# Start-up re-plan: both leading token groups' K/V projected from resident weight slabs parked in the wo area, with staged wo loads and a two-deep mu buffer

A Trainium2 kernel in raw Bass for eight cores, reviewed for correctness before it was run.

## The reference

~~~python
import numpy as np
import jax
import jax.numpy as jnp
def _softmax(x, axis=-1):
    return jax.nn.softmax(x, axis=axis)
def _gelu(x):
    return jax.nn.gelu(x, approximate=True)
def _silu(x):
    return jax.nn.silu(x)
def _sigmoid(x):
    return jax.nn.sigmoid(x)
def _layernorm(x, axis=-1, eps=1e-5):
    m = jnp.mean(x, axis=axis, keepdims=True)
    v = jnp.var(x, axis=axis, keepdims=True)
    return (x - m) / jnp.sqrt(v + eps)
def _scatter_add(tgt, idx, src, axis=0):
    return tgt.at[idx].add(src)
def _segment_sum(src, seg, n):
    return jax.ops.segment_sum(src, seg, n)
kernel_name = 'mk_seq_postln_d1_jaxref_2048_c16edf'
def setup_inputs(seed: int = 0):
    np.random.seed(seed)
    _w = jnp.asarray
    def _L0_attn_setup():
        import jax, jax.numpy as jnp
        import numpy as np
        N_HEAD = 16
        N_KV_HEAD = 4
        WINDOW = 256
        ROPE_BASE = 10000.0
        def _rotate_half(x):
            h = x.shape[-1] // 2
            return jnp.concatenate([-x[..., h:], x[..., :h]], axis=-1)
        def _rope_cos_sin(T, D):
            inv_freq = 1.0 / ROPE_BASE ** (jnp.arange(0, D, 2, dtype=jnp.float32) / D)
            t = jnp.arange(T, dtype=jnp.float32)
            freqs = t[:, None] * inv_freq[None, :]
            emb = jnp.concatenate([freqs, freqs], axis=-1)
            return (jnp.cos(emb)[None, None], jnp.sin(emb)[None, None])
        def _masks(T, w):
            tq = jnp.arange(T)
            tk = jnp.arange(T)
            causal = tk[None, :] <= tq[:, None]
            i_blk = tq // w * w
            k_start = jnp.maximum(0, i_blk - w // 2)
            upper = tq - (i_blk - k_start)
            local = (tk[None, :] >= k_start[:, None]) & (tk[None, :] <= upper[:, None])
            return (causal, local)
        key = jax.random.key(seed)
        k0, k1, k2, k3, k4 = jax.random.split(key, 5)
        B, T, C = (1, 2048, 2048)
        D = C // N_HEAD
        s = 0.02
        return {'x': jax.random.normal(k0, (B, T, C), dtype=jnp.float32), 'wq': jax.random.normal(k1, (C, N_HEAD * D), dtype=jnp.float32) * s, 'wk': jax.random.normal(k2, (C, N_KV_HEAD * D), dtype=jnp.float32) * s, 'wv': jax.random.normal(k3, (C, N_KV_HEAD * D), dtype=jnp.float32) * s, 'wo': jax.random.normal(k4, (C, C), dtype=jnp.float32) * s}
    _L0_attn_in = _L0_attn_setup()
    def _L0_ffn_setup():
        import jax, jax.numpy as jnp
        import numpy as np
        LN_EPS = 1e-05
        L2_EPS = 1e-12
        def _l2norm(v, axis):
            n = jnp.sqrt(jnp.sum(v * v, axis=axis, keepdims=True))
            return v / jnp.maximum(n, L2_EPS)
        key = jax.random.key(seed)
        ks = jax.random.split(key, 4)
        B, N, D, E, S, H = (8, 2048, 2048, 16, 128, 512)
        x = jax.random.normal(ks[0], (B, N, D), dtype=jnp.float32)
        mu = jax.random.normal(ks[1], (D, E, S), dtype=jnp.float32) / np.sqrt(D)
        W1 = jax.random.normal(ks[2], (E, D, H), dtype=jnp.float32) * np.sqrt(2.0 / D)
        W2 = jax.random.normal(ks[3], (E, H, D), dtype=jnp.float32) * np.sqrt(2.0 / (H + D))
        return {'x': x, 'gamma': jnp.ones((D,), jnp.float32), 'beta': jnp.zeros((D,), jnp.float32), 'mu': mu, 'scale': jnp.ones((1,), jnp.float32), 'W1': W1, 'b1': jnp.zeros((E, H), jnp.float32), 'W2': W2, 'b2': jnp.zeros((E, D), jnp.float32)}
    _L0_ffn_in = _L0_ffn_setup()
    _d = {
        "L0_attn_x": _L0_attn_in["x"],
        "L0_attn_wq": _L0_attn_in["wq"],
        "L0_attn_wk": _L0_attn_in["wk"],
        "L0_attn_wv": _L0_attn_in["wv"],
        "L0_attn_wo": _L0_attn_in["wo"],
        "L0_ffn_gamma": _L0_ffn_in["gamma"],
        "L0_ffn_beta": _L0_ffn_in["beta"],
        "L0_ffn_mu": _L0_ffn_in["mu"],
        "L0_ffn_scale": _L0_ffn_in["scale"],
        "L0_ffn_W1": _L0_ffn_in["W1"],
        "L0_ffn_b1": _L0_ffn_in["b1"],
        "L0_ffn_W2": _L0_ffn_in["W2"],
        "L0_ffn_b2": _L0_ffn_in["b2"],
    }
    _x0 = _d["L0_attn_x"]
    _d["L0_attn_x"] = jax.random.normal(jax.random.fold_in(jax.random.key(seed), 1), (16, 2048, 2048), dtype=_x0.dtype)
    del _x0
    return _d
def reference(L0_attn_x, L0_attn_wq, L0_attn_wk, L0_attn_wv, L0_attn_wo, L0_ffn_gamma, L0_ffn_beta, L0_ffn_mu, L0_ffn_scale, L0_ffn_W1, L0_ffn_b1, L0_ffn_W2, L0_ffn_b2):
    def _L0_attn_ref(x, wq, wk, wv, wo):
        import jax, jax.numpy as jnp
        import numpy as np
        N_HEAD = 16
        N_KV_HEAD = 4
        WINDOW = 256
        ROPE_BASE = 10000.0
        def _rotate_half(x):
            h = x.shape[-1] // 2
            return jnp.concatenate([-x[..., h:], x[..., :h]], axis=-1)
        def _rope_cos_sin(T, D):
            inv_freq = 1.0 / ROPE_BASE ** (jnp.arange(0, D, 2, dtype=jnp.float32) / D)
            t = jnp.arange(T, dtype=jnp.float32)
            freqs = t[:, None] * inv_freq[None, :]
            emb = jnp.concatenate([freqs, freqs], axis=-1)
            return (jnp.cos(emb)[None, None], jnp.sin(emb)[None, None])
        def _masks(T, w):
            tq = jnp.arange(T)
            tk = jnp.arange(T)
            causal = tk[None, :] <= tq[:, None]
            i_blk = tq // w * w
            k_start = jnp.maximum(0, i_blk - w // 2)
            upper = tq - (i_blk - k_start)
            local = (tk[None, :] >= k_start[:, None]) & (tk[None, :] <= upper[:, None])
            return (causal, local)
        B, T, C = x.shape
        D = C // N_HEAD
        g = N_HEAD // N_KV_HEAD
        q = (x @ wq).reshape(B, T, N_HEAD, D)
        k = (x @ wk).reshape(B, T, N_KV_HEAD, D)
        v = (x @ wv).reshape(B, T, N_KV_HEAD, D)
        k = jnp.repeat(k, g, axis=2)
        v = jnp.repeat(v, g, axis=2)
        q = q.transpose(0, 2, 1, 3)
        k = k.transpose(0, 2, 1, 3)
        v = v.transpose(0, 2, 1, 3)
        cos, sin = _rope_cos_sin(T, D)
        q = q * cos + _rotate_half(q) * sin
        k = k * cos + _rotate_half(k) * sin
        scale = 1.0 / jnp.sqrt(jnp.asarray(D, dtype=q.dtype))
        scores = jnp.einsum('bhqd,bhkd->bhqk', q, k) * scale
        causal, local = _masks(T, WINDOW)
        neg = jnp.finfo(scores.dtype).min
        p_g = jax.nn.softmax(jnp.where(causal, scores, neg), axis=-1)
        p_l = jax.nn.softmax(jnp.where(local, scores, neg), axis=-1)
        out_g = jnp.einsum('bhqk,bhkd->bhqd', p_g, v)
        out_l = jnp.einsum('bhqk,bhkd->bhqd', p_l, v)
        out = 0.5 * (out_g + out_l)
        out = out.transpose(0, 2, 1, 3).reshape(B, T, C)
        return out @ wo
    def _L0_ffn_ref(x, gamma, beta, mu, scale, W1, b1, W2, b2):
        import jax, jax.numpy as jnp
        import numpy as np
        LN_EPS = 1e-05
        L2_EPS = 1e-12
        def _l2norm(v, axis):
            n = jnp.sqrt(jnp.sum(v * v, axis=axis, keepdims=True))
            return v / jnp.maximum(n, L2_EPS)
        B, N, D = x.shape
        _, E, S = mu.shape
        mean = jnp.mean(x, axis=-1, keepdims=True)
        var = jnp.mean(jnp.square(x - mean), axis=-1, keepdims=True)
        x_ln = (x - mean) / jnp.sqrt(var + LN_EPS) * gamma + beta
        x_n = _l2norm(x_ln, -1) * scale
        mu_n = _l2norm(mu, 0)
        logits = jnp.einsum('bnd,des->bnes', x_n, mu_n)
        dispatch = jax.nn.softmax(logits, axis=1)
        combine = jax.nn.softmax(logits.reshape(B, N, E * S), axis=-1)
        slot_in = jnp.einsum('bnd,bnes->besd', x_ln, dispatch)
        h = jax.nn.gelu(jnp.einsum('besd,edh->besh', slot_in, W1) + b1[None, :, None, :], approximate=False)
        slot_out = jnp.einsum('besh,ehd->besd', h, W2) + b2[None, :, None, :]
        out = jnp.einsum('bsd,bns->bnd', slot_out.reshape(B, E * S, D), combine)
        return out
    x = L0_attn_x
    x = _layernorm(x + _L0_attn_ref(x, L0_attn_wq, L0_attn_wk, L0_attn_wv, L0_attn_wo), axis=-1)
    x = _layernorm(x + _L0_ffn_ref(x, L0_ffn_gamma, L0_ffn_beta, L0_ffn_mu, L0_ffn_scale, L0_ffn_W1, L0_ffn_b1, L0_ffn_W2, L0_ffn_b2), axis=-1)
    return x
~~~

## The kernel before

This version passed the check below.

Parts that the change does not touch are left out, as marked.

~~~python
import numpy as np
import ml_dtypes
import contextlib
import concourse.bass as bass
import concourse.mybir as mybir
from concourse.bass_utils import run_bass_kernel_spmd
F32 = mybir.dt.float32
BF16 = mybir.dt.bfloat16
F16 = mybir.dt.float16
U8 = mybir.dt.uint8
AF = mybir.ActivationFunctionType
ALU = mybir.AluOpType
AX = mybir.AxisListType
BF = ml_dtypes.bfloat16
T = 2048
C = 2048
NH = 16
NKV = 4
NE = 16
HH = 512
NCH = 16
NELEM = 2
NSLAB = 24
LN_EPS = 1e-5
KB = 1024
ENGINES = ("sync", "tensor", "scalar", "vector", "gpsimd")
OWN = {"tensor": "T", "scalar": "S", "vector": "V", "gpsimd": "G"}
# ... lines 28 to 43 left out
class Prog:
    def __init__(self):
        self.queue = {e: [] for e in ENGINES}
        self.count = {}
        self.passed = {}
    def wait(self, eng, toks):
        for t in toks:
            if t is None:
# ... lines 52 to 56 left out
            if self.passed.get((eng, sem), 0) < val:
                self.passed[eng, sem] = val
                self.queue[eng].append((None, sem, val))
    def op(self, eng, fn, *toks, sem=None, by=1):
        self.wait(eng, toks)
        if sem is None:
            self.queue[eng].append((fn, None, 0))
# ... lines 64 to 66 left out
        return (sem, self.count[sem])
    def pe(self, fn, *toks, inc=False):
        return self.op("tensor", fn, *toks, sem="T" if inc else None)
    def act(self, fn, *toks):
        return self.op("scalar", fn, *toks, sem="S")
    def dve(self, fn, *toks):
        return self.op("vector", fn, *toks, sem="V")
    def pool(self, fn, *toks):
        before = self.last("gpsimd") if "G" in self.count else None
        return self.op("gpsimd", fn, *toks, before, sem="G")
    def dma(self, eng, sem, out, in_, *toks):
        return self.op(eng, lambda e, o=out, i=in_: e.dma_start(out=o, in_=i), *toks,
                       sem=sem, by=16)
    def last(self, eng):
        return (OWN[eng], self.count[OWN[eng]])
    def replay(self, name, e, sems):
        for fn, sem, n in self.queue[name]:
            if fn is None:
                e.wait_ge(sems[sem], n)
            else:
                inst = fn(e)
                if sem is not None:
                    inst.then_inc(sems[sem], n)
def build_program():
    nc = bass.Bass("TRN2", target_bir_lowering=False, dynamic_dma_scratch_size=8192)
    def dram(name, shape, dt, kind):
        return nc.dram_tensor(name, shape, dt, kind=kind).ap()
    IN, MID = "ExternalInput", "Internal"
    d_x = dram("x", [NELEM, T, C], F32, IN)
    d_xT = dram("xT_r", [NELEM * 4, 4, 128, 2048], F32, IN)
    d_qkv = dram("wqkv_r", [NSLAB, 128, 2048], F32, IN)
    d_wo = dram("wo", [C, C], F32, IN)
    d_mu = dram("mu_r", [NE, 128, 2048], F32, IN)
    d_mut = dram("mu_t", [NE * 4, 128, 512], F32, IN)
    d_w1 = dram("W1_r", [NE, 4, 128, 2048], F32, IN)
    d_w2 = dram("W2_r", [NE, 4, 128, 2048], F32, IN)
    d_b1 = dram("b1_r", [128, NE * 4], F32, IN)
    d_b2 = dram("b2", [NE, C], F32, IN)
    d_gam = dram("gamma", [1, C], F32, IN)
    d_bet = dram("beta", [1, C], F32, IN)
    d_scale = dram("scale", [1, 1], F32, IN)
    d_cs = dram("cs", [2, 128, T], F16, IN)
    d_tri = dram("tri", [128, 128], BF16, IN)
    d_id = dram("ident", [128, 128], BF16, IN)
    d_out = dram("out", [NELEM, T, C], F32, "ExternalOutput")
    d_x1 = dram("x1sp", [NELEM, T, C], F32, MID)
    d_xln = dram("xlnsp", [NELEM, T, C], BF16, MID)
    d_et = dram("etsp", [NCH, 128, 2048], BF16, MID)
    d_qkvc = dram("wqkv_c", [NSLAB, 128, 2048], BF16, MID)
    d_muc = dram("mu_c", [NE, 128, 2048], BF16, MID)
    d_inv = dram("inv_c", [NE, 128], F32, MID)
# ... lines 118 to 120 left out
    with st:
        E = st.enter_context
        TOTAL = 220992
        AR = E(nc.sbuf_tensor("AR", [128, TOTAL], U8)).ap()
        def v(off, dtype, cols):
            esz = {F32: 4, BF16: 2, F16: 2}[dtype]
            assert off % 4 == 0 and off + cols * esz <= TOTAL, (off, cols)
            return AR[:, off:off + cols * esz].bitcast(dtype)
        WO, XT, RING, RP, QB = 0, 65536, 81920, 94208, 102400
        KT, VA, OT, LOC = 120832, 137216, 153856, 170240
        Y, XL, GAM, EB, CONST = 174336, 190720, 194816, 203008, 218880
        wo = [v(WO + h * 4096, BF16, 2048) for h in range(NH)]
        xT = v(XT, BF16, 8192)
        ring = [v(o, BF16, 2048) for o in (RING, RING + 4096, RING + 8192, XL)]
        cosv = v(RP, F16, 512)
        sinv = v(RP + 1024, F16, 512)
        qraw = [v(RP + 2048 + i * 2048, F32, 512) for i in range(2)]
        t2v = [v(RP + 6144 + i * 1024, BF16, 512) for i in range(2)]
        qb = [v(QB + i * 1024, BF16, 512) for i in range(18)]
        kT = [v(KT + i * 4096, BF16, 2048) for i in range(NKV)]
        vaug = v(VA, BF16, 8320).rearrange("p (t k d) -> p t k d", t=16, k=4)
        oT = [v(OT + i * 8192, BF16, 4096).rearrange("p (a h d) -> p a h d", a=2, h=16)
              for i in range(2)]
        loc = [v(LOC + i * 512, BF16, 256).rearrange("p (a c) -> p a c", a=2) for i in range(2)]
        gpv = [v(LOC + 1024 + i * 512, F32, 128) for i in range(2)]
        osv = [v(LOC + 2048 + i * 1024, BF16, 512) for i in range(2)]
        yv = [v(Y + i * 8192, F32, 2048) for i in range(2)]
        xlb = [v(Y + i * 8192, BF16, 2048) for i in range(2)]
        gamv = v(GAM, BF16, 2048)
        betv = v(GAM + 4096, BF16, 2048)
        mut = [v(EB + 7936 + i * 2048, F32, 512) for i in range(3)]
        invb = v(XL, F32, 1024)
        ident = v(CONST, BF16, 128)
        tri = v(CONST + 256, BF16, 128)
        tri2 = tri.unsqueeze(1).broadcast_to([128, 2, 128])
        b1v = v(CONST + 512, F32, 64)
        ss = [v(CONST + 768 + i * 128, F32, 16) for i in range(2)]
        st6 = v(CONST + 1024, F32, 24)
        st6b = v(CONST + 1120, F32, 24)
        mv = v(CONST + 1216, F32, 2)
        pw = v(CONST + 1224, F32, 2)
        rs = v(CONST + 1232, F32, 2)
        nb = v(CONST + 1240, F32, 1)
# ... lines 164 to 172 left out
        csum = v(CONST + 1664, F32, 16)
        ssm = v(CONST + 1728, F32, 64)
        rtmp = v(CONST + 1984, F32, 16)
        mhalf16 = v(CONST + 2048, F32, 16)
        RE, RMU, RXL, MISC = 0, 65536, 131072, 196608
# ... lines 178 to 182 left out
        siT = [v(RMU + 40960 + i * 8192, BF16, 4096).rearrange("p (c s) -> p c s", c=16)
               for i in range(3)]
        rx = [v(RXL + n * 4096, BF16, 2048) for n in range(NCH)]
        xlnT = [v(212992, BF16, 2048), v(208896, BF16, 2048)]
        etst = v(204800, BF16, 2048)
# ... lines 188 to 192 left out
        sc = [E(nc.psum_tensor(f"sc{i}", [128, 1024], F32)).ap() for i in range(2)]
        ob = [E(nc.psum_tensor(f"ob{i}", [128, 512], F32)).ap() for i in range(2)]
        pr = [E(nc.psum_tensor(f"pr{i}", [128, 512], F32)).ap() for i in range(2)]
# ... lines 196 to 198 left out
        def after(n, fn):
            later.append((clock[0] + n, len(later), fn))
        def tick():
            clock[0] += 1
            due = [x for x in later if x[0] <= clock[0]]
# ... lines 204 to 206 left out
        def flush():
            while later:
                tick()
        tc0 = [p.dma("sync", "D_const", ident, d_id), p.dma("sync", "D_const", tri, d_tri),
               p.dma("sync", "D_const", b1v, d_b1),
               p.dma("sync", "D_const", scol, d_scale.partition_broadcast(128))][-1]
        p.dve(lambda e: e.memset(mhalf, -0.5))
        p.dve(lambda e: e.memset(mhalf16, -0.5))
        t_vone = p.dve(lambda e: e.memset(vaug[:, :, :, 128:129], 2.0))
        t_neg = p.dve(lambda e: e.tensor_scalar(out=tmp1, in0=scol, scalar1=-1.0, scalar2=None,
                                                op0=ALU.mult), tc0)
        t_const = p.dve(lambda e: e.tensor_tensor(out=negS, in0=scol, in1=tmp1, op=ALU.min), t_neg)
        p.wait("scalar", [t_const])
        p.wait("tensor", [t_const, tc0])
        p.wait("gpsimd", [t_const, tc0])
        pr_free = [None, None]
        sc_free = [None, None]
        ob_free = [None, None]
        recent = [1]
        held = [None]
        def take_pr(hold=False):
            i = 1 - (recent[0] if held[0] is None else held[0])
            if hold:
                assert held[0] is None
                held[0] = i
            return i
        def give_pr(i, t):
            pr_free[i] = t
            recent[0] = i
        t_xq = [None] * 4
        t_cs = [None]
        t_slab = {}
        t_ring_pe = [None] * 4
        t_ring_st = [None] * 4
        t_cache = {}
        t_xT_pe = [None]
        t_rope = [None]
        t_t2 = [None, None]
        t_kT = {}
        t_v = {}
        t_q = {}
        t_q_pe = [None] * 18
        t_qraw = [None, None]
        rn_q = [0]
        q_made = set()
        s_made = set()
        def load_xT(G, i):
            t_xq[i] = p.dma("gpsimd", f"D_xT{i}", xT[:, i * 2048:(i + 1) * 2048], d_xT[G, i],
                            t_xT_pe[0])
        def load_cs(G):
            g = G % 4
            p.dma("sync", "D_cs", cosv, d_cs[0][:, g * 512:(g + 1) * 512], t_rope[0])
            t_cs[0] = p.dma("sync", "D_cs", sinv, d_cs[1][:, g * 512:(g + 1) * 512], t_rope[0])
        kvs, qs = list(range(8)), list(range(8, NSLAB))
        slab_seq = [s for G in range(8) for s in (qs + kvs if G == 4 else kvs + qs)]
        used = [0]
        def load_slab(k):
            if k >= len(slab_seq):
                return
            s, i = slab_seq[k], k % 4
            if k < NSLAB:
                t = p.dma("gpsimd", f"D_ringc{i}", ring[i], d_qkv[s], t_ring_pe[i], t_ring_st[i])
                t_ring_st[i] = p.dma("sync", f"D_cst{i}", d_qkvc[s], ring[i], t)
                t_cache[s] = t_ring_st[i]
            else:
                t = p.dma("sync", f"D_ring{i}", ring[i], d_qkvc[s], t_ring_pe[i], t_ring_st[i],
                          t_cache[s])
            t_slab[k] = t
        def rope(b, tm, dst, done, *toks):
            i = rn_q[0] % 2
            rn_q[0] += 1
            ta = p.act(lambda e, b=b, i=i: e.activation(out=qraw[i], in_=pr[b], func=AF.Copy),
                       tm, t_qraw[i])
            give_pr(b, ta)
            tok = {}
            def products():
                tok[1] = p.dve(lambda e: e.tensor_tensor(out=dst, in0=qraw[i], in1=cosv,
                                                         op=ALU.mult), ta, t_cs[0], *toks)
                p.pool(lambda e: e.tensor_tensor(out=t2v[i][0:64, :], in0=qraw[i][64:128, :],
                                                 in1=sinv[64:128, :], op=ALU.mult),
                       ta, t_cs[0], t_t2[i])
                tok[2] = p.pool(lambda e: e.tensor_tensor(out=t2v[i][64:128, :],
                                                          in0=qraw[i][0:64, :],
                                                          in1=sinv[0:64, :], op=ALU.mult))
                t_qraw[i] = t_rope[0] = [tok[1], tok[2]]
            def total():
                t_t2[i] = p.dve(lambda e: e.tensor_tensor(out=dst, in0=dst, in1=t2v[i], op=ALU.add),
                                tok[1], tok[2])
                done(t_t2[i])
            after(1, products)
            after(6, total)
        def qk_item(G, s):
            k = used[0]
            used[0] += 1
            assert slab_seq[k] == s
            b = take_pr(hold=True)
            w = ring[k % 4]
            tm = None
            for c in range(NCH):
                tm = p.pe(lambda e, b=b, c=c, w=w: e.matmul(
                    out=pr[b], lhsT=w[:, c * 128:(c + 1) * 128],
                    rhs=xT[:, c * 512:(c + 1) * 512], start=c == 0, stop=c == NCH - 1),
                    t_slab[k], t_xq[c // 4], pr_free[b], inc=c == NCH - 1)
                if c % 4 == 3 and c < 15:
                    yield 1.05
            t_ring_pe[k % 4] = tm
            held[0] = None
            load_slab(k + 4)
            t_xT_pe[0] = tm
            g = G % 4
            if s < 4:
                def made(t):
                    t_kT[G, s] = t
                rope(b, tm, kT[s][:, g * 512:(g + 1) * 512], made, t_att[0])
            else:
                h = s - 8
                sl = (G * 16 + h) % 18
                def made(t):
                    t_q[G, h] = t
                    q_made.add((G, h))
                rope(b, tm, qb[sl], made, t_q_pe[sl])
            yield 1.05
        def v_item(G, kv):
            k = used[0]
            used[0] += 1
            assert slab_seq[k] == 4 + kv
            b = take_pr(hold=True)
            w = ring[k % 4]
            tm = None
            for a in range(4):
                for c in range(NCH):
                    tm = p.pe(lambda e, b=b, c=c, w=w, a=a: e.matmul(
                        out=pr[b][:, a * 128:(a + 1) * 128],
                        lhsT=xT[:, c * 512 + a * 128:c * 512 + (a + 1) * 128],
                        rhs=w[:, c * 128:(c + 1) * 128], start=c == 0, stop=c == NCH - 1),
                        t_slab[k], t_xq[c // 4], pr_free[b], inc=a == 3 and c == NCH - 1)
                if a < 3:
                    yield 1.05
            t_ring_pe[k % 4] = tm
            held[0] = None
            load_slab(k + 4)
            t_xT_pe[0] = tm
            g = G % 4
            t = p.act(lambda e, b=b, g=g, kv=kv: e.activation(
                out=vaug[:, g * 4:g * 4 + 4, kv, 0:128],
                in_=pr[b].rearrange("p (t d) -> p t d", t=4), func=AF.Copy), tm, t_att[0])
            give_pr(b, t)
            t_v[G, kv] = t
            yield 1.05
        def q_item(G, h):
            yield from qk_item(G, 8 + h)
        t_wo = [None]
        t_oT = {}
        t_oT_pe = [None, None]
        t_y_free = [None, None]
        t_gb = [None]
        t_xl_st = [None]
        t_xl = {}
        t_x1 = {}
        t_yx = {}
        def load_y(i, nt):
            el, n = i // 8, (i % 8) * 2 + nt
            t_yx[i, nt] = p.dma("sync", f"D_y{nt}", yv[nt], d_x[el, n * 128:(n + 1) * 128, :],
                                t_y_free[nt])
        def ln_stats(t_st, s6):
# ... lines 372 to 374 left out
            t = p.dve(lambda e: e.reciprocal(out=tmp1, in_=pw[:, 0:1]), t)
            return p.dve(lambda e: e.tensor_scalar(out=pw[:, 1:2], in0=mv[:, 1:2], scalar1=tmp1,
                                                   scalar2=LN_EPS, op0=ALU.mult, op1=ALU.add), t)
        def ln_pow(t):
            return p.pool(lambda e: e.tensor_tensor(out=rs, in0=pw, in1=mhalf, op=ALU.pow), t)
        def ln_bias(t):
            return p.dve(lambda e: e.tensor_scalar(out=nb, in0=mv[:, 0:1], scalar1=rs[:, 0:1],
                                                   scalar2=-1.0, op0=ALU.mult, op1=ALU.mult), t)
        def out_item(i, nt, dg):
            b = take_pr(hold=True)
            tm = None
            for h in range(NH):
                tm = p.pe(lambda e, b=b, h=h, dg=dg, nt=nt, i=i: e.matmul(
                    out=pr[b], lhsT=oT[i % 2][:, nt, h, :],
                    rhs=wo[h][:, dg * 512:(dg + 1) * 512], start=h == 0, stop=h == NH - 1),
                    t_wo[0], t_oT[i, h // 2], pr_free[b], inc=h == NH - 1)
                if h % 4 == 3 and h < 15:
                    yield 1.05
            t_oT_pe[i % 2] = tm
# ... lines 394 to 402 left out
        def ln1(i, nt, t6):
            el, n = i // 8, (i % 8) * 2 + nt
            y = yv[nt]
            xl = xlb[nt]
            tok = {}
            tok["w"] = ln_stats(t6, st6)
            def power():
                tok["p"] = ln_pow(tok["w"])
            def bias():
                tok["b"] = ln_bias(tok["p"])
            def apply():
                tx = p.act(lambda e: e.activation(out=y, in_=y, func=AF.Identity, bias=nb,
# ... lines 415 to 425 left out
            def stats():
                t_ss[el] = tok["m"] = p.act(lambda e: e.activation(
                    out=y[:, 1024:2048].bitcast(BF16), in_=xl, func=AF.Square,
                    accum_out=ss[el][:, n:n + 1]), tok["x"])
            def store():
                t_xl_st[0] = p.dma("sync", "D_xlst", d_xln[el, n * 128:(n + 1) * 128, :], xl,
                                   tok["x"])
# ... lines 433 to 446 left out
        def att_window(i):
            el, w = i // 8, i % 8
            G = i // 2
# ... lines 450 to 503 left out
            def pv_end(h, q):
# ... lines 505 to 532 left out
                if w == 0:
                    t = p.dve(lambda e, q=q, r=r: e.reciprocal(out=r[:, 0:1], in_=ob[q][:, 128:129]),
                              tm)
                    t = p.dve(lambda e, q=q, r=r, blk=blk: e.tensor_scalar(
                        out=blk, in0=ob[q][:, 0:128], scalar1=r[:, 0:1], scalar2=2.0,
                        op0=ALU.mult, op1=ALU.mult), t, wt)
                else:
                    t = p.dve(lambda e, q=q, r=r: e.reciprocal(out=r, in_=ob[q][:, 128:385:256]), tm)
                    t = p.dve(lambda e, q=q, r=r: e.tensor_scalar(
                        out=gpv[q], in0=ob[q][:, 0:128], scalar1=r[:, 0:1], scalar2=None,
                        op0=ALU.mult), t)
                    t = p.dve(lambda e, q=q, r=r, blk=blk: e.scalar_tensor_tensor(
                        out=blk, in0=ob[q][:, 256:384], scalar=r[:, 1:2], in1=gpv[q],
                        op0=ALU.mult, op1=ALU.add), t, wt)
                ob_free[q] = t
                t_blk[h, q] = t
            def turn(pair):
# ... lines 550 to 553 left out
                for x in range(4):
                    tm = p.pe(lambda e, pb=pb, src=src, x=x: e.transpose(
                        pb[:, x * 128:(x + 1) * 128], src[:, x * 128:(x + 1) * 128], ident),
                        t_blk[pair * 2, 0], t_blk[pair * 2, 1], t_blk[pair * 2 + 1, 0],
                        t_blk[pair * 2 + 1, 1], pr_free[b], inc=x == 3)
                t_os_pe[pair % 2] = tm
                ta = p.act(lambda e, pb=pb, pair=pair, i=i: e.activation(
                    out=oT[i % 2][:, :, pair * 2:pair * 2 + 2, :],
                    in_=pb[:, 0:512].rearrange("p (a h d) -> p a h d", a=2, h=2), func=AF.Copy),
                    tm, t_oT_pe[i % 2])
                give_pr(b, ta)
                t_oT[i, pair] = ta
            t_blk = {}
            c_s = [0.131 * 4 if x < nch - 1 else 0.131 * (ncol - 1024 * x) / 256 for x in range(nch)]
            c_p = [0.067 * (2 * w + 2), 0.067 * (2 * w + 4)]
            for h in range(NH + 1):
                if h < NH:
                    want_q(G, h)
                    scores(h, 0)
                    yield c_s[0]
                if h > 0:
                    pv(h - 1, 0)
                    yield c_p[0]
                for ch in range(1, (nch + 1) // 2 if h < NH else 0):
                    scores(h, ch)
                    yield c_s[ch]
                if h > 0:
                    pv(h - 1, 1)
                    pv_end(h - 1, 0)
                    yield c_p[1]
                for ch in range(max(1, (nch + 1) // 2), nch if h < NH else 0):
                    scores(h, ch)
                    yield c_s[ch]
                if h > 0:
                    pv_end(h - 1, 1)
                    yield 0.2
                if h >= 4 and h % 2 == 0:
                    turn((h - 4) // 2)
                    yield 0.3
            turn(7)
            yield 0.3
        scn = [0]
        t_mu_in = {}
        t_mu_sq = [None] * 3
        t_mu_all = {}
        t_inv = [None]
        mu_left = [0]
        def load_mut(j):
            if j < NE * 4:
                t_mu_in[j] = p.dma("sync", f"D_mut{j % 3}", mut[j % 3], d_mut[j], t_mu_sq[j % 3],
                                   t_eb_all[0])
        def mu_item(j):
            def square():
                t_mu_sq[j % 3] = p.act(lambda e: e.activation(
                    out=mut[j % 3], in_=mut[j % 3], func=AF.Square, accum_out=ssm[:, j:j + 1]),
                    t_mu_in[j])
            def more():
                mu_left[0] -= 1
                if j + 3 != MU_HALF and j + 3 != MU_HALF + 1 and j + 3 != MU_HALF + 2:
                    load_mut(j + 3)
            mu_left[0] += 1
            after(1, square)
            after(5, more)
        def mu_norms():
            t = p.dve(lambda e: e.tensor_reduce(out=rtmp, in_=ssm.rearrange("p (e q) -> p e q", q=4),
                                                axis=AX.X, op=ALU.add), t_mu_sq)
            t = p.dve(lambda e: e.tensor_scalar(out=rtmp, in0=rtmp, scalar1=1e-24, scalar2=None,
                                                op0=ALU.max), t)
            tok = {}
            def power():
                tok[0] = p.pool(lambda e: e.tensor_tensor(out=rtmp, in0=rtmp, in1=mhalf16,
                                                          op=ALU.pow), t)
            def store():
                t_inv[0] = p.op("sync", lambda e: e.dma_start(
                    out=d_inv.rearrange("e s -> s e"), in_=rtmp, allow_slow_non_contiguous=True),
                    tok[0], sem="D_inv", by=16)
            after(3, power)
            after(10, store)
        def scale_mu(k):
            e_ = (k + 9) % NE
            i = k if k < 7 else e_
            x = slab[i]
            def load():
                t_mu_in["s", k] = p.dma("gpsimd", f"D_mus{i}", x, d_mu[e_], t_mu_free[0],
                                        t_mu_all.get(9 + i) if k >= 7 else None)
            def scale():
                t_mu_use[k] = p.dve(lambda e: e.tensor_tensor(
                    out=x.rearrange("p (c s) -> p c s", c=16),
                    in0=x.rearrange("p (c s) -> p c s", c=16),
                    in1=invb[:, k % 8 * 128:(k % 8 + 1) * 128].unsqueeze(1).broadcast_to(
                        [128, 16, 128]), op=ALU.mult), t_mu_in["s", k], t_invb[k // 8])
            def store():
                t_mu_all[e_] = p.dma("sync", f"D_must{i}", d_muc[e_], x, t_mu_use[k])
            return load, scale, store
        t_mu_free = [None]
        t_mu_use = {}
        t_invb = [None, None]
        def load_inv(b):
            for k in range(b * 8, b * 8 + 8):
                e_ = (k + 9) % NE
                t_invb[b] = p.dma("sync", "D_invb", invb[:, k % 8 * 128:(k % 8 + 1) * 128],
                                  d_inv[e_:e_ + 1, :].partition_broadcast(128), t_inv[0],
                                  t_mu_free[0], t_mu_use.get(b * 8 - 1))
        def scale_all():
            t_mu_free[0] = [*t_ring_pe, t_rope[0], t_q[7, 15], t_xT_pe[0]]
            steps = [scale_mu(k) for k in range(NE)]
            load_inv(0)
            for k in range(7):
                after(1 + k, steps[k][0])
            for k in range(NE):
                if k >= 7:
                    after(GAP * (k - 7) + 30, steps[k][0])
                after(GAP * k + 20 + (40 if k >= 8 else 0), steps[k][1])
                after(GAP * k + 25 + (40 if k >= 8 else 0), steps[k][2])
            after(GAP * 7 + 25, lambda: load_inv(1))
        GAP = 14
        for x in range(4):
            load_xT(0, x)
            if x == 0:
                load_slab(0)
        load_cs(0)
        load_slab(1)
        load_slab(2)
        load_slab(3)
        for it in [qk_item(0, 0), qk_item(0, 1), qk_item(0, 2), qk_item(0, 3),
                   v_item(0, 0), v_item(0, 1), v_item(0, 2), v_item(0, 3),
                   q_item(0, 0), q_item(0, 1)]:
            for _ in it:
                tick()
        load_y(0, 0)
        load_y(0, 1)
        t_w12 = []
        def precast(j):
            e_ = j // 2
            src, dst = ((d_w1, d_w1c), (d_w2, d_w2c))[j % 2]
            t_w12.append(p.dma("gpsimd", "D_pre", dst[e_], src[e_]))
        def items_of(i):
            left = MU_AT.get(i, 0)
            for n, it in enumerate(plain_items(i)):
                if left and n % 2:
                    left -= 1
                    yield ("m",)
                yield it
            assert not left
        def plain_items(i):
            G = i // 2
            out = [("o", i - 1, nt, dg) for nt in range(2) for dg in range(4)] if i else []
            if i == 0:
                yield from [("q", 0, h) for h in range(2, 16)]
            if i % 2 == 0 and G < 7:
                if i == 0:
                    yield ("x", 1)
                    yield ("wo",)
                kv = []
                if G != 3:
                    kv = [("k", G + 1, s) for s in range(4)] + [("v", G + 1, s) for s in range(4)]
                kv += [("q", G + 1, 0), ("q", G + 1, 1)]
                if i == 8:
                    out = []
                yield from out[0:2]
                for n in range(2, 8):
                    yield from out[n:n + 1]
                    yield from kv[n - 2:n - 1]
                yield from kv[6:]
            elif G < 7:
                qs = [("q", G + 1, h) for h in range(2, 16)]
                for n in range(14):
                    if n < 8:
                        yield out[n]
                    yield qs[n]
                if G < 6 and G != 3:
                    yield ("x", G + 2)
            else:
                yield from out
        MU_AT = {1: 11, 2: 9, 3: 11, 8: 5, 9: 11, 10: 9, 11: 8}
        mu_next = [0]
        MU_HALF = sum(n for i, n in MU_AT.items() if i < 8)
        pre_at = {i: [] for i in range(16)}
        for j in range(32):
            pre_at[2 + j * 12 // 32].append(j)
        att = [None]
        proj = [None]
        spent = [0.0, 0.0]
        def step_att():
            c = next(att[0], None)
            if c is None:
                att[0] = None
                return
            spent[0] += c
            tick()
        def step_proj():
            c = next(proj[0], None)
            if c is None:
                proj[0] = None
                return
            spent[1] += c
            tick()
        def want_q(G, h):
            while (G, h) not in q_made:
                if proj[0] is None:
                    tick()
                else:
                    step_proj()
        def proj_stream(i):
            for it in items_of(i):
                kind = it[0]
                if kind == "q":
                    _, G, h = it
                    if G > 0 and h >= 2:
                        while (2 * G - 1, h - 2) not in s_made:
                            step_att()
                    yield from q_item(G, h)
                elif kind == "k":
                    yield from qk_item(it[1], it[2])
                elif kind == "v":
                    yield from v_item(it[1], it[2])
                elif kind == "o":
                    yield from out_item(it[1], it[2], it[3])
                elif kind == "m":
                    mu_item(mu_next[0])
                    mu_next[0] += 1
                elif kind == "wo":
                    for h in range(NH):
                        t_wo[0] = p.dma("gpsimd", "D_wo", wo[h], d_wo[h * 128:(h + 1) * 128, :])
                    p.dma("gpsimd", "D_gb", gamv, d_gam.partition_broadcast(128))
                    t_gb[0] = p.dma("gpsimd", "D_gb", betv, d_bet.partition_broadcast(128))
                else:
                    for x in range(4):
                        load_xT(it[1], x)
                    load_cs(it[1])
        for i in range(16):
            w = i % 8
            c_att = 16 * (0.131 * (2 * w + 1.5) + 0.067 * (4 * w + 6) + 0.15)
            n_it = len(list(items_of(i)))
            c_proj = 4.2 * n_it * (2.0 if i == 15 else 1.0)
            if i in (min(MU_AT), 8):
                for j in range(3):
                    load_mut((0 if i < 8 else MU_HALF) + j)
            if i == max(MU_AT) + 1:
                mu_norms()
            if i == 14:
                scale_all()
            pre = list(pre_at[i])
            if i == 8:
                first = [qk_item(4, s) for s in range(4)] + [v_item(4, kv) for kv in range(4)]
                outs = [out_item(7, nt, dg) for nt in range(2) for dg in range(4)]
                for it in [x for two in zip(first, outs) for x in two]:
                    for _ in it:
                        tick()
                for x in range(4):
                    load_xT(5, x)
                load_cs(5)
            att[0] = att_window(i)
            proj[0] = proj_stream(i)
            spent[:] = [0.0, 0.0]
            step_att()
            while att[0] is not None or proj[0] is not None:
                fa = spent[0] / c_att if att[0] is not None else 9e9
                fp = spent[1] / c_proj if proj[0] is not None else 9e9
                if pre and min(fa, fp) >= 1 - len(pre) / (len(pre_at[i]) + 0.5):
                    precast(pre.pop(0))
                if fa <= fp:
                    step_att()
                else:
                    step_proj()
            for j in pre:
                precast(j)
        t_att_end = [t_att[0], p.last("gpsimd"), p.last("scalar"), p.last("vector")]
        t_proj_end = [*t_ring_pe, t_rope[0], t_q[7, 15]]
        sl_tok = {}
        def load_mu_slab(j, *toks):
            sl_tok[j] = p.dma("sync", f"D_sl{j}", slab[j], d_muc[j], t_mu_all[j], *toks)
        rx_tok = {}
        def load_xln(el, n, *toks):
            rx_tok[n] = p.dma("sync", f"D_rx{n}", rx[n], d_xln[el, n * 128:(n + 1) * 128, :],
                              t_xl[el, n], *toks)
        def make_rn(el):
            r = rn[el]
            t = p.dve(lambda e: e.tensor_scalar(out=rtmp, in0=ss[el], scalar1=1e-24, scalar2=None,
                                                op0=ALU.max), t_ss[el])
            t = p.pool(lambda e: e.tensor_tensor(out=r, in0=rtmp, in1=mhalf16, op=ALU.pow), t)
            return p.dve(lambda e: e.tensor_scalar(out=r, in0=r, scalar1=scol, scalar2=None,
                                                   op0=ALU.mult), t)
        assert len(t_mu_all) == NE
        for j in range(9):
            sl_tok[j] = t_mu_use[7 + j]
# ... lines 840 to 847 left out
        def turn_x(el, n, hf):
            pb = ob[hf].bitcast(BF16)
            tm = None
            for c in range(8):
                o = (hf * 8 + c) * 128
                tm = p.pe(lambda e, pb=pb, c=c, o=o, src=rx[n]: e.transpose(
                    pb[:, c * 128:(c + 1) * 128], src[:, o:o + 128], ident),
                    rx_tok[n], ob_free[hf], inc=c == 7)
            t = p.dve(lambda e, pb=pb, n=n, hf=hf: e.tensor_copy(
                out=xlnT[n % 2][:, hf * 1024:(hf + 1) * 1024], in_=pb), tm, t_xT_free[n % 2])
            ob_free[hf] = t
            t_xT2.setdefault((el, n), []).append(t)
        for nt in range(2):
            for dg in range(4):
                for _ in out_item(15, nt, dg):
                    tick()
            if nt == 0:
                turn_x(0, 0, 0)
# ... lines 866 to 869 left out
        def first_phase_done():
            assert not later
            t_a_end = [t_out_pe, t_xl_st[0], t_x1[1, 14], t_x1[1, 15], t_ss[1],
                       p.last("scalar"), p.last("vector"), p.last("gpsimd")]
            t_rn[1] = make_rn(1)
            for n in range(10, NCH):
                load_xln(0, n, t_a_end)
            return t_a_end
        t_w12_all = t_w12[-1]
        t_etst = [t_att_end]
# ... lines 880 to 1183 left out
        for s in sorted(p.count):
            if s.startswith("D_"):
                p.wait("sync", [(s, p.count[s])])
        sems = {s: E(nc.semaphore(s)) for s in sorted(p.count)}
        block = E(nc.Block())
# ... lines 1189 to 1243 left out
~~~

## The change

The first two 512-token groups now compute K and V back to back from one load of the eight K/V weight slabs, so these slabs are not fetched again for group 1. The memory of `wo`, idle until the first output projection, holds group 0's x and twelve weight slabs. `wo` is then loaded piece by piece as those places fall free. Group 1 gets its own cos/sin tables in the unused half of the exp buffer, and the mu staging shrinks from three buffers to two to make room.

~~~diff
--- before.py
+++ after.py
@@ -130,11 +130,15 @@
         KT, VA, OT, LOC = 120832, 137216, 153856, 170240
         Y, XL, GAM, EB, CONST = 174336, 190720, 194816, 203008, 218880
         wo = [v(WO + h * 4096, BF16, 2048) for h in range(NH)]
         xT = v(XT, BF16, 8192)
-        ring = [v(o, BF16, 2048) for o in (RING, RING + 4096, RING + 8192, XL)]
+        xT0 = v(WO + 49152, BF16, 8192)
+        place_w = [v(o, BF16, 2048) for o in [WO + i * 4096 for i in range(12)]
+                   + [RING, RING + 4096, RING + 8192, XL]]
         cosv = v(RP, F16, 512)
         sinv = v(RP + 1024, F16, 512)
+        cos1 = v(EB + 7936, F16, 512)
+        sin1 = v(EB + 7936 + 1024, F16, 512)
         qraw = [v(RP + 2048 + i * 2048, F32, 512) for i in range(2)]
         t2v = [v(RP + 6144 + i * 1024, BF16, 512) for i in range(2)]
         qb = [v(QB + i * 1024, BF16, 512) for i in range(18)]
         kT = [v(KT + i * 4096, BF16, 2048) for i in range(NKV)]
@@ -147,9 +151,9 @@
         yv = [v(Y + i * 8192, F32, 2048) for i in range(2)]
         xlb = [v(Y + i * 8192, BF16, 2048) for i in range(2)]
         gamv = v(GAM, BF16, 2048)
         betv = v(GAM + 4096, BF16, 2048)
-        mut = [v(EB + 7936 + i * 2048, F32, 512) for i in range(3)]
+        mut = [v(EB + 9984 + i * 2048, F32, 512) for i in range(2)]
         invb = v(XL, F32, 1024)
         ident = v(CONST, BF16, 128)
         tri = v(CONST + 256, BF16, 128)
         tri2 = tri.unsqueeze(1).broadcast_to([128, 2, 128])
@@ -234,11 +238,14 @@
             pr_free[i] = t
             recent[0] = i
         t_xq = [None] * 4
         t_cs = [None]
+        t_cs1 = [None]
+        t_x0 = [None] * 4
+        t_x0_pe = [None]
         t_slab = {}
-        t_ring_pe = [None] * 4
-        t_ring_st = [None] * 4
+        t_w_pe = [None] * 16
+        t_w_st = [None] * 16
         t_cache = {}
         t_xT_pe = [None]
         t_rope = [None]
         t_t2 = [None, None]
@@ -250,103 +257,125 @@
         rn_q = [0]
         q_made = set()
         s_made = set()
         def load_xT(G, i):
-            t_xq[i] = p.dma("gpsimd", f"D_xT{i}", xT[:, i * 2048:(i + 1) * 2048], d_xT[G, i],
-                            t_xT_pe[0])
+            if G == 0:
+                t_x0[i] = p.dma("gpsimd", f"D_xS{i}", xT0[:, i * 2048:(i + 1) * 2048], d_xT[0, i])
+            else:
+                t_xq[i] = p.dma("gpsimd", f"D_xT{i}", xT[:, i * 2048:(i + 1) * 2048], d_xT[G, i],
+                                t_xT_pe[0])
+        def read_xT(G, tm):
+            if G == 0:
+                t_x0_pe[0] = tm
+            else:
+                t_xT_pe[0] = tm
         def load_cs(G):
             g = G % 4
+            if G == 1:
+                p.dma("sync", "D_cs1", cos1, d_cs[0][:, 512:1024])
+                t_cs1[0] = p.dma("sync", "D_cs1", sin1, d_cs[1][:, 512:1024])
+                return
             p.dma("sync", "D_cs", cosv, d_cs[0][:, g * 512:(g + 1) * 512], t_rope[0])
             t_cs[0] = p.dma("sync", "D_cs", sinv, d_cs[1][:, g * 512:(g + 1) * 512], t_rope[0])
         kvs, qs = list(range(8)), list(range(8, NSLAB))
-        slab_seq = [s for G in range(8) for s in (qs + kvs if G == 4 else kvs + qs)]
-        used = [0]
+        slab_seq = [(G, s) for G in range(8)
+                    for s in (qs + kvs if G == 4 else qs if G == 1 else kvs + qs)]
+        slab_at = {x: k for k, x in enumerate(slab_seq)}
+        for s in kvs:
+            slab_at[1, s] = slab_at[0, s]
+        def w_place(k):
+            return k if k < 8 else 8 + k % 8 if k < NSLAB else 12 + k % 4
         def load_slab(k):
             if k >= len(slab_seq):
                 return
-            s, i = slab_seq[k], k % 4
+            s, i = slab_seq[k][1], w_place(k)
             if k < NSLAB:
-                t = p.dma("gpsimd", f"D_ringc{i}", ring[i], d_qkv[s], t_ring_pe[i], t_ring_st[i])
-                t_ring_st[i] = p.dma("sync", f"D_cst{i}", d_qkvc[s], ring[i], t)
-                t_cache[s] = t_ring_st[i]
+                t_slab[k] = p.dma("gpsimd", f"D_wc{i}", place_w[i], d_qkv[s], t_w_pe[i], t_w_st[i])
+                if k >= 8:
+                    store_slab(k)
             else:
-                t = p.dma("sync", f"D_ring{i}", ring[i], d_qkvc[s], t_ring_pe[i], t_ring_st[i],
-                          t_cache[s])
-            t_slab[k] = t
-        def rope(b, tm, dst, done, *toks):
+                t_slab[k] = p.dma("sync", f"D_w{i}", place_w[i], d_qkvc[s], t_w_pe[i], t_w_st[i],
+                                  t_cache[s])
+        def store_slab(k):
+            s, i = slab_seq[k][1], w_place(k)
+            t_w_st[i] = t_cache[s] = p.dma("sync", f"D_cst{i}", d_qkvc[s], place_w[i], t_slab[k])
+        def slab_done(G, k, tm):
+            t_w_pe[w_place(k)] = tm
+            if 8 <= k < 16:
+                load_slab(k + 8)
+            elif k >= 20:
+                load_slab(k + 4)
+        def rope(G, b, tm, dst, done, *toks):
+            co, si, tcs = (cos1, sin1, t_cs1) if G == 1 else (cosv, sinv, t_cs)
             i = rn_q[0] % 2
             rn_q[0] += 1
             ta = p.act(lambda e, b=b, i=i: e.activation(out=qraw[i], in_=pr[b], func=AF.Copy),
                        tm, t_qraw[i])
             give_pr(b, ta)
             tok = {}
             def products():
-                tok[1] = p.dve(lambda e: e.tensor_tensor(out=dst, in0=qraw[i], in1=cosv,
-                                                         op=ALU.mult), ta, t_cs[0], *toks)
+                tok[1] = p.dve(lambda e: e.tensor_tensor(out=dst, in0=qraw[i], in1=co,
+                                                         op=ALU.mult), ta, tcs[0], *toks)
                 p.pool(lambda e: e.tensor_tensor(out=t2v[i][0:64, :], in0=qraw[i][64:128, :],
-                                                 in1=sinv[64:128, :], op=ALU.mult),
-                       ta, t_cs[0], t_t2[i])
+                                                 in1=si[64:128, :], op=ALU.mult),
+                       ta, tcs[0], t_t2[i])
                 tok[2] = p.pool(lambda e: e.tensor_tensor(out=t2v[i][64:128, :],
                                                           in0=qraw[i][0:64, :],
-                                                          in1=sinv[0:64, :], op=ALU.mult))
+                                                          in1=si[0:64, :], op=ALU.mult))
                 t_qraw[i] = t_rope[0] = [tok[1], tok[2]]
             def total():
                 t_t2[i] = p.dve(lambda e: e.tensor_tensor(out=dst, in0=dst, in1=t2v[i], op=ALU.add),
                                 tok[1], tok[2])
                 done(t_t2[i])
             after(1, products)
             after(6, total)
         def qk_item(G, s):
-            k = used[0]
-            used[0] += 1
-            assert slab_seq[k] == s
+            k = slab_at[G, s]
             b = take_pr(hold=True)
-            w = ring[k % 4]
+            w = place_w[w_place(k)]
+            xt, tx = (xT0, t_x0) if G == 0 else (xT, t_xq)
             tm = None
             for c in range(NCH):
-                tm = p.pe(lambda e, b=b, c=c, w=w: e.matmul(
+                tm = p.pe(lambda e, b=b, c=c, w=w, xt=xt: e.matmul(
                     out=pr[b], lhsT=w[:, c * 128:(c + 1) * 128],
-                    rhs=xT[:, c * 512:(c + 1) * 512], start=c == 0, stop=c == NCH - 1),
-                    t_slab[k], t_xq[c // 4], pr_free[b], inc=c == NCH - 1)
+                    rhs=xt[:, c * 512:(c + 1) * 512], start=c == 0, stop=c == NCH - 1),
+                    t_slab[k], tx[c // 4], pr_free[b], inc=c == NCH - 1)
                 if c % 4 == 3 and c < 15:
                     yield 1.05
-            t_ring_pe[k % 4] = tm
             held[0] = None
-            load_slab(k + 4)
-            t_xT_pe[0] = tm
+            slab_done(G, k, tm)
+            read_xT(G, tm)
             g = G % 4
             if s < 4:
                 def made(t):
                     t_kT[G, s] = t
-                rope(b, tm, kT[s][:, g * 512:(g + 1) * 512], made, t_att[0])
+                rope(G, b, tm, kT[s][:, g * 512:(g + 1) * 512], made, t_att[0])
             else:
                 h = s - 8
                 sl = (G * 16 + h) % 18
                 def made(t):
                     t_q[G, h] = t
                     q_made.add((G, h))
-                rope(b, tm, qb[sl], made, t_q_pe[sl])
+                rope(G, b, tm, qb[sl], made, t_q_pe[sl])
             yield 1.05
         def v_item(G, kv):
-            k = used[0]
-            used[0] += 1
-            assert slab_seq[k] == 4 + kv
+            k = slab_at[G, 4 + kv]
             b = take_pr(hold=True)
-            w = ring[k % 4]
+            w = place_w[w_place(k)]
+            xt, tx = (xT0, t_x0) if G == 0 else (xT, t_xq)
             tm = None
             for a in range(4):
                 for c in range(NCH):
-                    tm = p.pe(lambda e, b=b, c=c, w=w, a=a: e.matmul(
+                    tm = p.pe(lambda e, b=b, c=c, w=w, a=a, xt=xt: e.matmul(
                         out=pr[b][:, a * 128:(a + 1) * 128],
-                        lhsT=xT[:, c * 512 + a * 128:c * 512 + (a + 1) * 128],
+                        lhsT=xt[:, c * 512 + a * 128:c * 512 + (a + 1) * 128],
                         rhs=w[:, c * 128:(c + 1) * 128], start=c == 0, stop=c == NCH - 1),
-                        t_slab[k], t_xq[c // 4], pr_free[b], inc=a == 3 and c == NCH - 1)
+                        t_slab[k], tx[c // 4], pr_free[b], inc=a == 3 and c == NCH - 1)
                 if a < 3:
                     yield 1.05
-            t_ring_pe[k % 4] = tm
             held[0] = None
-            load_slab(k + 4)
-            t_xT_pe[0] = tm
+            slab_done(G, k, tm)
+            read_xT(G, tm)
             g = G % 4
             t = p.act(lambda e, b=b, g=g, kv=kv: e.activation(
                 out=vaug[:, g * 4:g * 4 + 4, kv, 0:128],
                 in_=pr[b].rearrange("p (t d) -> p t d", t=4), func=AF.Copy), tm, t_att[0])
@@ -593,25 +622,25 @@
             turn(7)
             yield 0.3
         scn = [0]
         t_mu_in = {}
-        t_mu_sq = [None] * 3
+        t_mu_sq = [None] * 2
         t_mu_all = {}
         t_inv = [None]
         mu_left = [0]
         def load_mut(j):
             if j < NE * 4:
-                t_mu_in[j] = p.dma("sync", f"D_mut{j % 3}", mut[j % 3], d_mut[j], t_mu_sq[j % 3],
-                                   t_eb_all[0])
+                t_mu_in[j] = p.dma("sync", f"D_mut{j % 2}", mut[j % 2], d_mut[j], t_mu_sq[j % 2],
+                                   t_eb_all[0], t_rope[0] if j < 3 else None)
         def mu_item(j):
             def square():
-                t_mu_sq[j % 3] = p.act(lambda e: e.activation(
-                    out=mut[j % 3], in_=mut[j % 3], func=AF.Square, accum_out=ssm[:, j:j + 1]),
+                t_mu_sq[j % 2] = p.act(lambda e: e.activation(
+                    out=mut[j % 2], in_=mut[j % 2], func=AF.Square, accum_out=ssm[:, j:j + 1]),
                     t_mu_in[j])
             def more():
                 mu_left[0] -= 1
-                if j + 3 != MU_HALF and j + 3 != MU_HALF + 1 and j + 3 != MU_HALF + 2:
-                    load_mut(j + 3)
+                if j + 2 != MU_HALF and j + 2 != MU_HALF + 1:
+                    load_mut(j + 2)
             mu_left[0] += 1
             after(1, square)
             after(5, more)
         def mu_norms():
@@ -654,9 +683,9 @@
                 t_invb[b] = p.dma("sync", "D_invb", invb[:, k % 8 * 128:(k % 8 + 1) * 128],
                                   d_inv[e_:e_ + 1, :].partition_broadcast(128), t_inv[0],
                                   t_mu_free[0], t_mu_use.get(b * 8 - 1))
         def scale_all():
-            t_mu_free[0] = [*t_ring_pe, t_rope[0], t_q[7, 15], t_xT_pe[0]]
+            t_mu_free[0] = [*t_w_pe[12:], t_rope[0], t_q[7, 15], t_xT_pe[0]]
             steps = [scale_mu(k) for k in range(NE)]
             load_inv(0)
             for k in range(7):
                 after(1 + k, steps[k][0])
@@ -671,18 +700,22 @@
             load_xT(0, x)
             if x == 0:
                 load_slab(0)
         load_cs(0)
-        load_slab(1)
-        load_slab(2)
-        load_slab(3)
-        for it in [qk_item(0, 0), qk_item(0, 1), qk_item(0, 2), qk_item(0, 3),
-                   v_item(0, 0), v_item(0, 1), v_item(0, 2), v_item(0, 3),
-                   q_item(0, 0), q_item(0, 1)]:
+        load_cs(1)
+        for k in range(1, 8):
+            load_slab(k)
+        for x in range(4):
+            load_xT(1, x)
+        for k in range(8, 16):
+            load_slab(k)
+        for G in range(2):
+            for it in [qk_item(G, s) for s in range(4)] + [v_item(G, kv) for kv in range(4)]:
+                for _ in it:
+                    tick()
+        for it in [q_item(0, 0), q_item(0, 1)]:
             for _ in it:
                 tick()
-        load_y(0, 0)
-        load_y(0, 1)
         t_w12 = []
         def precast(j):
             e_ = j // 2
             src, dst = ((d_w1, d_w1c), (d_w2, d_w2c))[j % 2]
@@ -699,12 +732,18 @@
             G = i // 2
             out = [("o", i - 1, nt, dg) for nt in range(2) for dg in range(4)] if i else []
             if i == 0:
                 yield from [("q", 0, h) for h in range(2, 16)]
-            if i % 2 == 0 and G < 7:
-                if i == 0:
-                    yield ("x", 1)
-                    yield ("wo",)
+                yield ("store",)
+                yield from [("q", 1, 0), ("q", 1, 1)]
+            elif i == 1:
+                for h in range(2, 16):
+                    yield ("q", 1, h)
+                    if h % 2:
+                        yield ("wo", [12, 14, 8, 10, 0, 4, 6][h // 2 - 1])
+                yield ("x", 2)
+                yield from out
+            elif i % 2 == 0 and G < 7:
                 kv = []
                 if G != 3:
                     kv = [("k", G + 1, s) for s in range(4)] + [("v", G + 1, s) for s in range(4)]
                 kv += [("q", G + 1, 0), ("q", G + 1, 1)]
@@ -724,9 +763,9 @@
                 if G < 6 and G != 3:
                     yield ("x", G + 2)
             else:
                 yield from out
-        MU_AT = {1: 11, 2: 9, 3: 11, 8: 5, 9: 11, 10: 9, 11: 8}
+        MU_AT = {1: 8, 2: 9, 3: 11, 8: 5, 9: 11, 10: 9, 11: 11}
         mu_next = [0]
         MU_HALF = sum(n for i, n in MU_AT.items() if i < 8)
         pre_at = {i: [] for i in range(16)}
         for j in range(32):
@@ -771,13 +810,20 @@
                     yield from out_item(it[1], it[2], it[3])
                 elif kind == "m":
                     mu_item(mu_next[0])
                     mu_next[0] += 1
+                elif kind == "store":
+                    for k in range(8):
+                        store_slab(k)
+                    load_y(0, 0)
+                    load_y(0, 1)
                 elif kind == "wo":
-                    for h in range(NH):
-                        t_wo[0] = p.dma("gpsimd", "D_wo", wo[h], d_wo[h * 128:(h + 1) * 128, :])
-                    p.dma("gpsimd", "D_gb", gamv, d_gam.partition_broadcast(128))
-                    t_gb[0] = p.dma("gpsimd", "D_gb", betv, d_bet.partition_broadcast(128))
+                    for h in range(it[1], 4 if it[1] == 0 else it[1] + 2):
+                        t_wo[0] = p.dma("gpsimd", "D_wo", wo[h], d_wo[h * 128:(h + 1) * 128, :],
+                                        t_x0_pe[0] if h >= 12 else [t_w_pe[h], t_w_st[h]])
+                    if it[1] == 6:
+                        p.dma("gpsimd", "D_gb", gamv, d_gam.partition_broadcast(128))
+                        t_gb[0] = p.dma("gpsimd", "D_gb", betv, d_bet.partition_broadcast(128))
                 else:
                     for x in range(4):
                         load_xT(it[1], x)
                     load_cs(it[1])
@@ -786,9 +832,9 @@
             c_att = 16 * (0.131 * (2 * w + 1.5) + 0.067 * (4 * w + 6) + 0.15)
             n_it = len(list(items_of(i)))
             c_proj = 4.2 * n_it * (2.0 if i == 15 else 1.0)
             if i in (min(MU_AT), 8):
-                for j in range(3):
+                for j in range(2):
                     load_mut((0 if i < 8 else MU_HALF) + j)
             if i == max(MU_AT) + 1:
                 mu_norms()
             if i == 14:
@@ -818,9 +864,9 @@
                     step_proj()
             for j in pre:
                 precast(j)
         t_att_end = [t_att[0], p.last("gpsimd"), p.last("scalar"), p.last("vector")]
-        t_proj_end = [*t_ring_pe, t_rope[0], t_q[7, 15]]
+        t_proj_end = [*t_w_pe[12:], t_rope[0], t_q[7, 15]]
         sl_tok = {}
         def load_mu_slab(j, *toks):
             sl_tok[j] = p.dma("sync", f"D_sl{j}", slab[j], d_muc[j], t_mu_all[j], *toks)
         rx_tok = {}
~~~

## The check

The check is the build for the chip, then a run in the instruction-level simulator with its race detector on. The run must end, and the outputs must be finite and agree with the reference within bounds. The ways it can end:

A. it passes
B. a data race: two accesses to the same memory (SBUF, PSUM or DRAM) that nothing orders, a PSUM bank conflict among them
C. a semaphore race: a wait that different increments can meet, or an increment or clear that is not ordered with a wait and can change what the wait sees
D. deadlock or hang: instructions wait on each other for ever, whether the build finds the cycle, the simulator stops, or the run times out
E. NaN or inf turns up in an output or on the way
F. wrong values: finite, but they differ from the reference by more than the check allows
G. a read of memory that was never written or still holds another tile's data, or an access out of bounds
H. the build refuses the kernel: no space, an operand or instruction that the hardware rules do not allow, or a check of the builder such as low-precision accumulation
I. the chip stops the program with an error

## The review, before the run

All queues are filled in emission order, and every wait names a token that was already issued. A cyclic wait is therefore hard to build. What remains is overlap, stale tokens and build-time key errors.

**Weight places.** `w_place` gives k=0..7 places 0..7, k=8..15 and k=16..23 places 8..15, and later slabs 12+k%4.
- `slab_done` loads k+8 for 8≤k<16 and k+4 for k≥20, always into the place just read. For example, k=20 and k=24 both map to 12.
- Each load waits on `t_w_pe[i], t_w_st[i]`, so both the matmul reads and the cache store are done.
- Slabs 16..19 trigger nothing, which leaves places 8..11 to `wo`.
- The sequence has 24+16+6·24=184 slabs. Use order matches `slab_seq`, including group 4 with q before k/v.

**Cache.** Stores of k<8 are issued at `("store",)` in window 0. Their first reload, k=40, is issued from k=36 in window 1 and waits on `t_cache[s]`. Slabs 8..23 are stored at load time.

**wo.** The list `[12,14,8,10,0,4,6]` covers all sixteen rows once.
- Rows 12..15 overlay `xT0` (49152..65536) and wait on `t_x0_pe[0]`, whose last writer is q(0,15) in window 0.
- Rows 0..11 wait on the last PE read and the store. For rows 0..7 that read is group 1's K/V.
- `t_wo[0]` is the full count of 256 before any out item is emitted.

**xT and tables.** Group 2 reloads `xT` after q(1,15). `load_cs(2)` waits on `t_rope[0]`, and the last products were emitted by the tick after that item.
- `cos1/sin1` occupy EB+7936..9984 and `mut` occupies EB+9984..14080, so they are disjoint.
- The old `mut` lived in this half during windows with w≤3, so exp should not use it there.
- At w=4 the ACT write is ordered after the pool and DVE table reads by pool → DVE add → `t_q` → PE scores → ACT.

**mu buffers.** `MU_AT` sums to 28+36=64. Window 1 has 30 plain items and 15 odd slots for 8; window 11 has 23 items and 11 slots.
- `more` loads j+2 five ticks after item j. Even with tickless `wo` items, j and j+2 are at least 8 ticks apart, so `t_mu_in[j]` exists.
- The skips at 28 and 29 match the two loads at window 8.
- The last square is emitted one tick into the final q item of window 11, before `mu_norms`.

**Semaphores.** Each `D_wc`, `D_cst` and `D_w` has one DMA in flight. `D_cs1` is waited at its total. About 27 more names are added, which should stay below the 256 on the core, of which some are reserved.

**Generator re-entry.** `want_q` inside attention could step a projection that steps attention. By window 1 every (0,h) is already in `q_made`, since q(1,0) and q(1,1) supply eight ticks after q(0,15).

**Least trust.** Window 1 now emits its eight out items consecutively. Projection progress tops out near 92.4/159.6=0.58, while attention was already pushed past 0.75 by `s_made`. The two `ln1` calls are then about 16 ticks apart with shared `rs`, `nb` and `mv`, where interleaving used to give 32 or more.
- If the delayed use of `rs` were emitted later than that, the next `ln_pow` could overwrite it.
- The existing tail loop over `out_item(15, nt, dg)` appears to have the same 16-tick spacing and passed.
- The next `load_y` has roughly 37 ticks before `t_yx[1, 0]` is needed.

The delays themselves are not shown, so this stays a small risk. Arithmetic and layouts are unchanged, and every new place is written before it is read.

A 0.79, B 0.06, C 0.02, D 0.02, E 0.01, F 0.04, G 0.01, H 0.04, I 0.01

Forecast: A

## The result

The version passed the check. It also gave the right result on a Trainium2 chip.

## Why

Every fill of the parked memory names the last reader and the last store of the bytes it replaces. Those tokens are final when the fill is emitted. No variants with a part left out are shown, so this is an argument from the code, backed by the simulator pass and the right result on the chip.

**wo over the parked slabs.** Places 0..7 hold slabs k=0..7, which both leading groups read because `slab_at[1, s] = slab_at[0, s]`.
- The later read is group 1's, and `slab_done` records it in `t_w_pe` in the start-up loop.
- The cache store is emitted in window 0 by `("store",)`.
- The wo pieces come in window 1 with `[t_w_pe[h], t_w_st[h]]`, so both tokens are the final ones. A wo piece emitted before the store item would have found `t_w_st[h]` still `None`, and `d_qkvc` could then have received wo's bytes.
- Places 8..11 are last used by k=16..19. `slab_done` requests k+8 for `8 <= k < 16` and k+4 for `k >= 20`, and `w_place` sends every k from 24 on to places 12..15, so no later slab refills them. Had later slabs kept the `8 + k % 8` mapping, some of them would have landed in the bytes of wo rows 8..11.

**wo over xT0.** Rows 12..15 start at 12·4096 = 49152, exactly where `xT0` starts. They wait on `t_x0_pe[0]`, whose last update is q(0,15) in window 0. Had group 0 stayed in `t_xT_pe`, the group 1 K/V items would have mixed the two reader tokens.

**wo before its use.** The list `[12, 14, 8, 10, 0, 4, 6]` covers sixteen rows once. All seven items precede `yield from out`, so `t_wo[0]` is 16·16 = 256 when an out item names it. The DMA page of the Trainium skill says an intermediate count does not tell which bytes have landed. The total is the value that is safe here.

**Cache reload.** Slab k=40 is the first reload of a K slab. It is requested when k=36 is done, in window 1, and it names `t_cache[s]`. The stores were emitted in window 0, so the key exists and the load waits for the write to DRAM.

**Tables and mu.** `cos1` and `sin1` fill EB+7936..9984, and the two mu buffers fill EB+9984..14080.
- The old mu buffers started at EB+7936 and were in use in windows 1 to 3 and 8 to 11 of a version that passed. This supports the view that exp leaves that space alone for w ≤ 3.
- `rope` picks the second tables only for `G == 1`. Group 5, with the same `g`, goes through `load_cs` into `cosv`.
- Item j requests j+2 five ticks later, by which time `square` of j has been emitted. `MU_AT` gives 28 + 36 = 64, and the skips at 28 and 29 match the two loads at window 8. Keeping three skips would have left one tile unloaded, and its `square` would have failed on a missing key while the program was built.

**Out items in a row.** Window 1 emits all eight out items after the projections, so the two `ln1` chains share `rs`, `nb` and `mv` at closer spacing. The pass shows that the outputs came out right. The delays inside `ln1` are in lines left out, so what margin remains is not settled.

Also not settled are the layout of the exp buffer and the full semaphore count. By names, the change adds 28 semaphores net, and the build accepted them.

## On a chip

On the chip up to sixteen engines finish one transfer independently, so a wait on a partial count can pass with data missing; this rests on the DMA page of the Trainium skill. Here the sixteen wo loads share `D_wo` and are waited for at their total, and the chip gave the right result.

## The review in hindsight

The forecast was right. The deciding step was to match each overlay with the last token of its former owner: "For rows 0..7 that read is group 1's K/V", together with the finding that no later slab refills places 8..11 after slabs 16..19, which leaves them to wo. The review credited this to 16..19 triggering no load; the mapping of later slabs to `12+k%4`, which it also noted, is what keeps them out of these places. The check that `t_wo[0]` is 256 before any out item closed the other half.

The mu bookkeeping was worked out with counts rather than trusted: 28+36=64, the odd slots per window, and the skips at 28 and 29. Comparing the new tables with the old place of `mut` was a sound way around the exp buffer lines that are left out.

The place named as least trusted, the closely spaced `ln1` calls, did not make the check fail. The review said that the delays were not shown and kept the risk small. One number is slightly off: the change adds 28 semaphore names net, not about 27, which has no effect on the verdict.

## What to carry to other kernels

When idle memory is lent to early data, list for each piece of it the last reader and any store that still drains it, and check that both tokens are already final at the point in emission order where the owner's load is queued. In a builder that captures tokens as it emits, a token taken too early is a missing key, which stops the build, or it is `None` or old and the wait silently shrinks. When several DMAs in flight together fill one buffer under one semaphore, make sure that the consumer names the total, since a partial count does not say which bytes have landed.
